# A change to a kernel

A Trainium2 kernel in Tile for eight cores. Each change is traced through the code before it is run; then its result is given, and at the end why.

## The inputs

From the reference program:

~~~python
kernel_name = 'mk_flamingo_gated_d1_seqx_r8_f89165'
~~~

The reference program's inputs, by name, type and shape, before any split over the cores:

~~~text
x: bfloat16 [4, 256, 128]
ctx_1024: bfloat16 [4, 512, 128]
g_xattn: bfloat16 [1]
g_ffn: bfloat16 [1]
L0_xattn_ln_g: bfloat16 [128]
L0_xattn_ln_b: bfloat16 [128]
L0_xattn_cln_g: bfloat16 [128]
L0_xattn_cln_b: bfloat16 [128]
L0_xattn_Wq: bfloat16 [128, 1024]
L0_xattn_Wkv: bfloat16 [128, 128]
L0_xattn_Wo: bfloat16 [1024, 128]
L0_xattn_Wff1: bfloat16 [128, 1024]
L0_xattn_Wff2: bfloat16 [512, 128]
L0_ffn_gate_w: bfloat16 [8, 128]
L0_ffn_correction_bias: bfloat16 [8]
L0_ffn_Wg: bfloat16 [8, 128, 64]
L0_ffn_Wu: bfloat16 [8, 128, 64]
L0_ffn_Wd: bfloat16 [8, 64, 128]
L0_ffn_Wg_s: bfloat16 [128, 64]
L0_ffn_Wu_s: bfloat16 [128, 64]
L0_ffn_Wd_s: bfloat16 [64, 128]
~~~

## The kernel

This version passes the check below.

~~~python
import concourse.tile as tile
from concourse import mybir, bass
F32 = mybir.dt.float32
F16 = mybir.dt.float16
BF = mybir.dt.bfloat16
AF = mybir.ActivationFunctionType
ALU = mybir.AluOpType
ET = mybir.EngineType
EPS = 1e-5
PAD = -1e30
DROP = -3e38
def input_shard_spec():
    return {
        "x": (("core_a", "core_b"), "hbm", None),
        "ctx_1024": (("core_a", "core_b"), None, None),
    }
def kernel(tc, ins, outs):
    nc = tc.nc
    P = 128
    V, A, G, PE = nc.vector, nc.scalar, nc.gpsimd, nc.tensor
    ins = {k: h[tuple(slice(None) for _ in h.shape)] for k, h in ins.items()}
    with tc.sbuf_pool(name="sb", bufs=1) as sb, tc.psum_pool(name="ps", bufs=1) as ps:
        def T(shape, dt, name):
            return sb.tile(shape, dt, name=name)
        def row(n):
            return ins[n].unsqueeze(0)
        with tc.manual_schedule(engines={ET.PE, ET.Activation, ET.DVE, ET.Pool, ET.SP}):
            def load(t, src):
                nc.sync.dma_start(out=t, in_=src)
            x = T([P, 128], BF, "x")
            load(x[:], ins["x"][0])
            ctx = T([P, 4, 128], BF, "ctx")
            ctxv = ins["ctx_1024"][0].rearrange("(p a) c -> p a c", a=4)
            load(ctx[:, 0:2, :], ctxv[:, 0:2, :])
            load(ctx[:, 2:4, :], ctxv[:, 2:4, :])
            wq = T([P, 1024], BF, "wq")
            load(wq[:], ins["L0_xattn_Wq"][:, :])
            gxr = T([2, P], BF, "gxr")
            load(gxr[0:1, :], row("L0_xattn_ln_g"))
            load(gxr[1:2, :], row("L0_xattn_ln_b"))
            gcr = T([2, P], BF, "gcr")
            load(gcr[0:1, :], row("L0_xattn_cln_g"))
            load(gcr[1:2, :], row("L0_xattn_cln_b"))
            wkv = T([P, 128], BF, "wkv")
            load(wkv[:], ins["L0_xattn_Wkv"][:, :])
            wff1 = T([P, 1024], BF, "wff1")
            load(wff1[:], ins["L0_xattn_Wff1"][:, :])
            misc = T([1, 10], BF, "misc")
            load(misc[:, 0:1], row("g_xattn"))
            load(misc[:, 1:2], row("g_ffn"))
            load(misc[:, 2:10], row("L0_ffn_correction_bias"))
            gw = T([8, 128], BF, "gw")
            load(gw[:], ins["L0_ffn_gate_w"][:, :])
            wob = T([P, 8, 128], BF, "wob")
            load(wob[:], ins["L0_xattn_Wo"].rearrange("(j p) c -> p j c", j=8))
            wff2 = T([P, 4, 128], BF, "wff2")
            load(wff2[:], ins["L0_xattn_Wff2"].rearrange("(p a) c -> p a c", a=4))
            wg = T([P, 8, 64], BF, "wg")
            load(wg[:], ins["L0_ffn_Wg"].rearrange("e h i -> h e i"))
            wu = T([P, 8, 64], BF, "wu")
            load(wu[:], ins["L0_ffn_Wu"].rearrange("e h i -> h e i"))
            wsh = T([P, 2, 64], BF, "wsh")
            load(wsh[:, 0, :], ins["L0_ffn_Wg_s"][:, :])
            load(wsh[:, 1, :], ins["L0_ffn_Wu_s"][:, :])
            wd = T([P, 4, 128], BF, "wd")
            load(wd[:], ins["L0_ffn_Wd"].rearrange("e i h -> (e i) h").rearrange("(p a) h -> p a h", a=4))
            wds = T([64, 128], BF, "wds")
            load(wds[:], ins["L0_ffn_Wd_s"][:, :])
            zero = T([P, 512], BF, "zero")
            V.memset(zero[:], 0.0)
            mhalf = T([P, 8], F32, "mhalf")
            V.memset(mhalf[:], -0.5)
            dum = T([P, 1], F32, "dum")
            A.activation(dum[:], mhalf[:, 0:1], AF.Exp)
            ident32 = T([P, P], F32, "ident32")
            G.memset(ident32[:], 1.0)
            G.affine_select(ident32[:], ident32[:], pattern=[[1, P]], compare_op=ALU.is_equal, fill=0.0, base=0, channel_multiplier=-1)
            ident = T([P, P], BF, "ident")
            V.tensor_copy(ident[:], ident32[:])
            ident16 = T([P, P], F16, "ident16")
            V.tensor_copy(ident16[:], ident32[:])
            ones1 = T([1, P], BF, "ones1")
            V.memset(ones1[:], 1.0)
            v1 = T([P, 4, 65], F16, "v1")
            V.memset(v1[:, :, 64:65], 1.0)
            def dummy(d_p, n, cols=512):
                for _ in range(n):
                    PE.matmul(d_p[:, 0:cols], lhsT=zero[:, 0:128], rhs=zero[:, 0:cols], start=True, stop=True)
            d_p = ps.tile([P, 512], F32, name="d_p", tag="proj")
            dummy(d_p, 8)
            st = T([P, 5, 6], F32, "st")
            mv = T([P, 5, 2], F32, "mv")
            vv = T([P, 5], F32, "vv")
            rr = T([P, 5], F32, "rr")
            xh = T([P, 128], F32, "xh")
            ch = T([P, 4, 128], F16, "ch")
            def stats(i, src):
                V.bn_stats(st[:, i, :], src)
                V.bn_aggr(mv[:, i, :], st[:, i, :])
            def rstd(lo, hi, mul, add):
                G.tensor_scalar(vv[:, lo:hi], mv[:, lo:hi, 1], mul, add, op0=ALU.mult, op1=ALU.add)
                G.tensor_tensor(rr[:, lo:hi], vv[:, lo:hi], mhalf[:, lo:hi], op=ALU.pow)
            def chat(a):
                V.tensor_scalar(ch[:, a, :], ctx[:, a, :], mv[:, a, 0:1], rr[:, a:a + 1], op0=ALU.subtract, op1=ALU.mult)
            stats(4, x[:])
            rstd(4, 5, 1.0 + EPS, EPS * EPS)
            stats(0, ctx[:, 0, :])
            stats(1, ctx[:, 1, :])
            rstd(0, 2, 1.0, EPS)
            V.tensor_scalar(xh[:], x[:], mv[:, 4, 0:1], rr[:, 4:5], op0=ALU.subtract, op1=ALU.mult)
            gx_p = ps.tile([P, 2], BF, name="gx_p", tag="sim", bufs=2)
            xT_p = ps.tile([P, P], F32, name="xT_p", tag="sim", bufs=2)
            PE.transpose(gx_p[:], gxr[:], ident[0:2, 0:2])
            PE.transpose(xT_p[:], xh[:], ident32[:])
            gx = T([P, 2], F32, "gx")
            A.copy(gx[:], gx_p[:])
            stats(2, ctx[:, 2, :])
            stats(3, ctx[:, 3, :])
            rstd(2, 4, 1.0, EPS)
            xhi = T([P, P], F16, "xhi")
            xn32 = T([P, P], F32, "xn32")
            xlo = T([P, P], F16, "xlo")
            A.activation(xhi[:], xT_p[:], AF.Identity, scale=gx[:, 0:1], bias=gx[:, 1:2])
            A.activation(xn32[:], xT_p[:], AF.Identity, scale=gx[:, 0:1], bias=gx[:, 1:2])
            G.tensor_tensor(xlo[:], xn32[:], xhi[:], op=ALU.subtract)
            chat(0)
            chat(1)
            qT = T([P, 8, P], F16, "qT")
            kT = T([P, 4, P], F16, "kT")
            cnT = T([P, 4, P], F16, "cnT")
            q_p = ps.tile([P, 8, P], F32, name="q_p", tag="sim", bufs=2)
            gc_p = ps.tile([P, 2], BF, name="gc_p", tag="av", bufs=2)
            cT_p = ps.tile([P, 4, P], F16, name="cT_p", tag="misc")
            k_p = ps.tile([P, 4, P], F32, name="k_p", tag="av", bufs=2)
            fg_p = ps.tile([P, 4, P], F32, name="fg_p", tag="av", bufs=2)
            gc = T([P, 2], F32, "gc")
            wk2 = T([P, 2, 64], BF, "wk2")
            wk2f = wk2[:].rearrange("p a b -> p (a b)")
            def qmm(lo, hi):
                for j in range(lo, hi):
                    PE.matmul(q_p[:, j, :], lhsT=wq[:, j * P:(j + 1) * P], rhs=xhi[:], start=True, stop=True)
            def ff1(f_p, half, xpart, first):
                for a in range(4):
                    wcol = wff1[:, half * 512 + a:half * 512 + 512:4]
                    PE.matmul(f_p[:, a, :], lhsT=wcol, rhs=xpart[:], start=(first and a == 0), stop=not first, skip_group_check=True)
            dummy(d_p, 1)
            PE.transpose(gc_p[:], gcr[:], ident[0:2, 0:2])
            A.copy(gc[:], gc_p[:])
            qmm(0, 2)
            PE.transpose(cT_p[:, 0, :], ch[:, 0, :], ident16[:])
            PE.transpose(cT_p[:, 1, :], ch[:, 1, :], ident16[:])
            qmm(2, 8)
            A.copy(wk2[:], wkv[:, 0:64].unsqueeze(1).broadcast_to([P, 2, 64]))
            V.tensor_scalar(cnT[:, 0:2, :], cT_p[:, 0:2, :], gc[:, 0:1], gc[:, 1:2], op0=ALU.mult, op1=ALU.add)
            PE.matmul(k_p[:, 0:2, :], lhsT=wk2f, rhs=cnT[:, 0:2, :], start=True, stop=True)
            A.copy(qT[:, 0:4, :], q_p[:, 0:4, :])
            A.copy(qT[:, 4:8, :], q_p[:, 4:8, :])
            chat(2)
            chat(3)
            ff1(fg_p, 1, xhi, True)
            V.tensor_copy(kT[:, 0:2, :], k_p[:, 0:2, :])
            PE.transpose(cT_p[:, 2, :], ch[:, 2, :], ident16[:])
            PE.transpose(cT_p[:, 3, :], ch[:, 3, :], ident16[:])
            ff1(fg_p, 1, xlo, False)
            th = T([P, 512], F32, "th")
            A.activation(th[:], fg_p[:].rearrange("p a t -> p (a t)"), AF.Tanh, scale=0.5)
            V.tensor_scalar(cnT[:, 2:4, :], cT_p[:, 2:4, :], gc[:, 0:1], gc[:, 1:2], op0=ALU.mult, op1=ALU.add)
            attn = T([P, 8, 128], F32, "attn")
            ahi = T([P, 8, 128], F16, "ahi")
            alo = T([P, 8, 128], F16, "alo")
            attnT = T([P, 5, 2, P], F16, "attnT")
            attnT32 = T([P, 3, P], F32, "attnT32")
            pt = T([P, 8, 2, 4, P], F16, "pt")
            rinv = T([P, 8, 2], F32, "rinv")
            proj = []
            def sim01(b):
                s_p = ps.tile([P, 2, 2, 2, P], F32, name="s_p", tag="sim", bufs=2)
                for kk in range(2):
                    for j in range(2):
                        for par in range(2):
                            PE.matmul(s_p[:, par, j, kk, :], lhsT=kT[64 * par:64 * par + 64, 2 * b + kk, :],
                                      rhs=qT[64 * par:64 * par + 64, j, :], start=True, stop=True)
                A.activation(pt[:, 0:2, :, 2 * b:2 * b + 2, :].rearrange("p j a k t -> p a j (k t)"),
                             s_p[:].rearrange("p a j k t -> p a j (k t)"), AF.Exp, scale=0.125)
            def sim(j):
                s_p = ps.tile([P, 2, 4, P], F32, name="s_p", tag="sim", bufs=2)
                for kb in range(4):
                    for par in range(2):
                        PE.matmul(s_p[:, par, kb, :], lhsT=kT[64 * par:64 * par + 64, kb, :],
                                  rhs=qT[64 * par:64 * par + 64, j, :], start=True, stop=True)
                A.activation(pt[:, j].rearrange("p a k t -> p (a k t)"), s_p[:].rearrange("p a k t -> p (a k t)"), AF.Exp, scale=0.125)
            def av(j):
                av_p = ps.tile([P, 2, 65], F32, name="av_p", tag="av" if j < 6 else "sim", bufs=2)
                for kb in range(4):
                    for h in range(2):
                        PE.matmul(av_p[:, h, :], lhsT=pt[:, j, h, kb, :], rhs=v1[:, kb, :],
                                  start=(kb == 0 and h == 0), stop=(kb == 3), skip_group_check=True)
                V.reciprocal(rinv[:, j, :], av_p[:, :, 64])
                V.tensor_tensor(attn[:, j].rearrange("p (h d) -> p h d", h=2), av_p[:, :, 0:64], rinv[:, j, :].unsqueeze(2).broadcast_to([P, 2, 64]), op=ALU.mult)
                if j < 5:
                    G.tensor_copy(ahi[:, j], attn[:, j])
                    G.tensor_tensor(alo[:, j], attn[:, j], ahi[:, j], op=ALU.subtract)
            def trans(j):
                if j < 5:
                    aT_p = ps.tile([P, 2, P], F16, name="aT_p", tag="misc")
                    PE.transpose(aT_p[:, 0, :], ahi[:, j, :], ident16[:])
                    PE.transpose(aT_p[:, 1, :], alo[:, j, :], ident16[:])
                    V.tensor_copy(attnT[:, j], aT_p[:])
                else:
                    aT32_p = ps.tile([P, P], F32, name="aT32_p", tag="av", bufs=2)
                    PE.transpose(aT32_p[:], attn[:, j, :], ident32[:])
                    V.tensor_copy(attnT32[:, j - 5], aT32_p[:])
            def oproj(j):
                if j < 5:
                    for h in range(2):
                        PE.matmul(proj[0][:], lhsT=attnT[:, j, h, :], rhs=wob[:, j, :], start=(j == 0 and h == 0), stop=False)
                else:
                    PE.matmul(proj[0][:], lhsT=attnT32[:, j - 5, :], rhs=wo[:, j - 5, :], start=False, stop=(j == 7))
            def ff2(f):
                for a in range(4):
                    PE.matmul(proj[0][:], lhsT=f[:, a * P:(a + 1) * P], rhs=wff2[:, a, :], start=False, stop=False)
            sim01(0)
            fu_p = ps.tile([P, 4, P], F32, name="fu_p", tag="proj")
            PE.matmul(k_p[:, 2:4, :], lhsT=wk2f, rhs=cnT[:, 2:4, :], start=True, stop=True)
            V.tensor_copy(kT[:, 2:4, :], k_p[:, 2:4, :])
            ff1(fu_p, 0, xhi, True)
            ff1(fu_p, 0, xlo, False)
            sim01(1)
            v_p = ps.tile([P, 4, 64], F32, name="v_p", tag="misc")
            for a in range(4):
                PE.matmul(v_p[:, a, :], lhsT=cnT[:, a, :], rhs=wkv[:, 64:128], start=True, stop=True)
            V.tensor_copy(v1[:, :, 0:64], v_p[:])
            sim(2)
            sg = T([P, 512], F32, "sg")
            ff32 = T([P, 512], F32, "ff32")
            V.scalar_tensor_tensor(sg[:], th[:], 1.0, fg_p[:].rearrange("p a t -> p (a t)"), op0=ALU.add, op1=ALU.mult)
            V.scalar_tensor_tensor(ff32[:], sg[:], 0.5, fu_p[:].rearrange("p a t -> p (a t)"), op0=ALU.mult, op1=ALU.mult)
            prm_p = ps.tile([P, 32], F32, name="prm_p", tag="misc")
            PE.matmul(prm_p[:, 0:10], lhsT=ones1[:], rhs=misc[:], start=True, stop=True)
            PE.matmul(prm_p[:, 10:18], lhsT=gw[:], rhs=ident[0:8, 0:8], start=True, stop=True)
            prm = T([P, 18], F32, "prm")
            V.tensor_copy(prm[:], prm_p[:, 0:18])
            avg = T([P, P], F32, "avg")
            G.memset(avg[:], 1.0 / 128)
            sim(3)
            av(0)
            av(1)
            ffhi = T([P, 512], F16, "ffhi")
            fflo = T([P, 512], F16, "fflo")
            tg = T([P, 2], F32, "tg")
            sim(4)
            A.activation(tg[:], prm[:, 0:2], AF.Tanh)
            gm_p = ps.tile([P, 8], F32, name="gm_p", tag="misc")
            PE.matmul(gm_p[:], lhsT=avg[:], rhs=prm[:, 10:18], start=True, stop=True)
            gwc = T([P, 8], F32, "gwc")
            V.tensor_tensor(gwc[:], prm[:, 17:9:-1], gm_p[:, ::-1], op=ALU.subtract)
            av(2)
            sim(5)
            wo = T([P, 3, 128], F32, "wo")
            trans(0)
            av(3)
            G.tensor_copy(ffhi[:], ff32[:])
            sim(6)
            proj.append(ps.tile([P, 128], F32, name="proj_p", tag="proj"))
            oproj(0)
            trans(1)
            av(4)
            G.tensor_copy(wo[:], wob[:, 5:8])
            G.tensor_tensor(fflo[:], ff32[:], ffhi[:], op=ALU.subtract)
            sim(7)
            A.activation(dum[:], mhalf[:, 0:1], AF.Sigmoid)
            oproj(1)
            trans(2)
            av(5)
            ff2(ffhi)
            trans(3)
            av(6)
            oproj(2)
            trans(5)
            oproj(3)
            trans(4)
            av(7)
            trans(6)
            oproj(5)
            oproj(4)
            ff2(fflo)
            oproj(6)
            trans(7)
            oproj(7)
            cbr = T([P, 8], F32, "cbr")
            G.tensor_copy(cbr[:], prm[:, 9:1:-1])
            tg25 = T([P, 1], F32, "tg25")
            G.tensor_scalar(tg25[:], tg[:, 1:2], 2.5, 0.0, op0=ALU.mult, op1=ALU.add)
            proj_p = proj[0]
            gs = T([P, 12], F32, "gs")
            G.memset(gs[:], PAD)
            m1 = T([P, 12], F32, "m1")
            G.memset(m1[:], PAD)
            sfc = T([P, 12], F32, "sfc")
            G.memset(sfc[:], PAD)
            m2 = T([P, 12], F32, "m2")
            G.memset(m2[:], PAD)
            x1 = T([P, 128], F32, "x1")
            V.scalar_tensor_tensor(x1[:], proj_p[:], tg[:, 0:1], x[:], op0=ALU.mult, op1=ALU.add)
            dt_p = ps.tile([P, 512], F32, name="dt_p", tag="sim", bufs=2)
            dummy(dt_p, 2)
            x1T_p = ps.tile([P, P], F32, name="x1T_p", tag="misc")
            PE.transpose(x1T_p[:], x1[:], ident32[:])
            st1 = T([P, 6], F32, "st1")
            mv1 = T([P, 2], F32, "mv1")
            V.bn_stats(st1[:], x1[:])
            V.bn_aggr(mv1[:], st1[:])
            x1T = T([P, P], F32, "x1T")
            V.tensor_copy(x1T[:], x1T_p[:])
            v1e = T([P, 1], F32, "v1e")
            r1 = T([P, 1], F32, "r1")
            G.tensor_scalar(v1e[:], mv1[:, 1:2], 1.0, EPS, op0=ALU.mult, op1=ALU.add)
            G.tensor_tensor(r1[:], v1e[:], mhalf[:, 0:1], op=ALU.pow)
            l_p = ps.tile([P, 8], F32, name="l_p", tag="proj")
            xs_p = ps.tile([64, 2, 128], F32, name="xs_p", tag="misc")
            dummy(dt_p, 2)
            PE.matmul(l_p[:], lhsT=x1T[:], rhs=gwc[:], start=True, stop=True)
            sco = T([P, 8], F32, "sco")
            A.activation(sco[:], l_p[:], AF.Sigmoid, scale=r1[:, 0:1])
            A.activation(dum[:], mhalf[:, 0:1], AF.Silu)
            for b in range(2):
                PE.matmul(xs_p[:, b, :], lhsT=ident32[:, b::2], rhs=x1[:], start=(b == 0), stop=False, skip_group_check=True)
            z = T([P, 128], BF, "z")
            V.tensor_scalar(z[:], x1[:], mv1[:, 0:1], r1[:, 0:1], op0=ALU.subtract, op1=ALU.mult)
            zT_p = ps.tile([P, P], BF, name="zT_p", tag="av", bufs=2)
            PE.transpose(zT_p[:], z[:], ident[:])
            dummy(dt_p, 2)
            sc = T([P, 8], F32, "sc")
            V.tensor_tensor(sc[:], sco[:], cbr[:], op=ALU.add)
            V.tensor_tensor(gs[:, 0:8].rearrange("p (g k) -> p g k", k=2), sc[:, 0::2].unsqueeze(2).broadcast_to([P, 4, 2]),
                            sc[:, 1::2].unsqueeze(2).broadcast_to([P, 4, 2]), op=ALU.add)
            V.max(m1[:, 0:8], gs[:])
            zT = T([P, P], BF, "zT")
            V.tensor_copy(zT[:], zT_p[:])
            gr = T([P, 12], F32, "gr")
            V.match_replace(gr[:], m1[:, 4:12], gs[:], DROP)
            V.scalar_tensor_tensor(sfc[:, 0:8], gr[:, 0:8], -1e38, sc[:], op0=ALU.is_gt, op1=ALU.mult)
            V.max(m2[:, 0:8], sfc[:])
            sr = T([P, 12], F32, "sr")
            V.match_replace(sr[:], m2[:, 4:12], sfc[:], DROP)
            w = T([P, 8, 16], BF, "w")
            ws = T([P, 1], F32, "ws")
            V.scalar_tensor_tensor(w[:, ::-1, :], sr[:, 0:8].unsqueeze(2).broadcast_to([P, 8, 16]), -1e38, sco[:].unsqueeze(2).broadcast_to([P, 8, 16]), op0=ALU.is_gt, op1=ALU.mult, accum_out=ws[:])
            g_p = ps.tile([P, 4, P], F32, name="g_p", tag="sim", bufs=2)
            u_p = ps.tile([P, 4, P], F32, name="u_p", tag="proj")
            sh_p = ps.tile([64, 2, P], F32, name="sh_p", tag="av", bufs=2)
            wgf = wg[:].rearrange("p e i -> p (e i)")
            wuf = wu[:].rearrange("p e i -> p (e i)")
            for a in range(4):
                PE.matmul(g_p[:, a, :], lhsT=wgf[:, a::4], rhs=zT[:], start=True, stop=True)
            for a in range(4):
                PE.matmul(u_p[:, a, :], lhsT=wuf[:, a::4], rhs=zT[:], start=True, stop=True)
            for k in range(2):
                PE.matmul(sh_p[:, k, :], lhsT=wsh[:, k, :], rhs=zT[:], start=True, stop=True)
            si = [T([P, 2, P], BF, "si0"), T([P, 2, P], BF, "si1")]
            for h in range(2):
                A.activation(si[h][:], g_p[:, 2 * h:2 * h + 2], AF.Silu)
            ssi = T([64, P], F32, "ssi")
            A.activation(ssi[:], sh_p[:, 0, :], AF.Silu)
            sus = T([64, P], F32, "sus")
            A.mul(sus[:], sh_p[:, 1, :], tg[0:64, 1:2])
            shh = T([64, P], BF, "shh")
            G.tensor_tensor(shh[:], ssi[:], sus[:], op=ALU.mult)
            hu = [T([P, 2, P], BF, "hu0"), T([P, 2, P], BF, "hu1")]
            for h in range(2):
                V.tensor_tensor(hu[h][:], si[h][:], u_p[:, 2 * h:2 * h + 2], op=ALU.mult)
            cw_p = ps.tile([P, P], F32, name="cw_p", tag="av", bufs=2)
            PE.matmul(cw_p[:], lhsT=w[:].rearrange("p e i -> p (e i)"), rhs=ident[:], start=True, stop=True)
            ws_p = ps.tile([64, 2], F32, name="ws_p", tag="av", bufs=2)
            for b in range(2):
                PE.matmul(ws_p[:, b:b + 1], lhsT=ident32[:, b::2], rhs=ws[:], start=True, stop=True)
            for b in range(2):
                PE.matmul(xs_p[:, b, :], lhsT=shh[:, b::2], rhs=wds[:], start=False, stop=(b == 1), skip_group_check=True)
            dummy(dt_p, 2)
            xs = T([64, 2, 128], F32, "xs")
            A.copy(xs[:], xs_p[:])
            wse = T([64, 2], F32, "wse")
            V.tensor_scalar(wse[:], ws_p[:], 1.0 / 16, 1e-20, op0=ALU.mult, op1=ALU.add)
            rn = T([64, 2], F32, "rn")
            hw = [T([P, 2, P], BF, "hw0"), T([P, 2, P], BF, "hw1")]
            V.tensor_tensor(hw[0][:], hu[0][:], cw_p[:].unsqueeze(1).broadcast_to([P, 2, P]), op=ALU.mult)
            V.tensor_tensor(hw[1][:], hu[1][:], cw_p[:].unsqueeze(1).broadcast_to([P, 2, P]), op=ALU.mult)
            V.reciprocal(wse[:], wse[:])
            G.tensor_tensor(rn[:], wse[:], tg25[0:64, 0:1].broadcast_to([64, 2]), op=ALU.mult)
            ro_p = ps.tile([64, 2, 512], F32, name="ro_p", tag="sim", bufs=2)
            for h in range(2):
                for b in range(2):
                    for a in range(2):
                        PE.matmul(ro_p[:, b, 0:128], lhsT=hw[h][:, a, b::2], rhs=wd[:, 2 * h + a, :], start=(h == 0 and a == 0), stop=(h == 1 and a == 1), skip_group_check=True)
            x2 = T([64, 2, 128], BF, "x2")
            for b in range(2):
                V.scalar_tensor_tensor(x2[:, b, :], ro_p[:, b, 0:128], rn[:, b:b + 1], xs[:, b, :], op0=ALU.mult, op1=ALU.add)
        every = T([64, 8, 256], BF, "every")
        with tc.collective(replica_groups=[list(range(8))], shared_outs=[every[:]], sems=1) as cc:
            (recv,) = cc.sems
            n = cc.remote_dma_broadcast_einops(every[:], x2[:].rearrange("p b c -> p (b c)"), remote_sem=recv, repeat="R p f -> S p R f")
            cc.wait_inc(recv, n, acquire=[every[:]])
        nc.sync.dma_start(out=outs[0][:, :, :].flatten_outer_dims().rearrange("(r p b) c -> p r (b c)", r=8, p=64), in_=every[:])
~~~

## The check

Each version is built for the chip and then run in the instruction-level simulator with its race detector on. The run must end, and the outputs must be finite and agree with the reference within bounds. A version can fail by a data race, a semaphore race, a deadlock, NaN or inf, wrong values, a read of memory that it has not written, or a refusal by the build. The simulator fills memory that was never written with NaN and refuses most reads of bytes that still belong to an earlier tile. Tile gives a tile its slot at its first write; tiles of one tag take their slots in the order in which the code first writes them, while other ready work may be reordered; a deadlock over slots is found when the kernel is built. The race detector takes semaphore waits and drains, with what follows from them, as order. Queue order serves between TensorE's matmuls and transposes, except in the row-tile case below; on another engine it does not order a compute instruction's write after an earlier compute instruction's read, whatever the distance. It also counts as data races, when nothing orders them, two engines on one PSUM bank and 32-partition quadrant, reads included; two matmuls from different row tiles of one tiling mode into one bank and quadrant; and two Pool instructions in which different Q7 cores both read or both write the same 16 partitions, the cores being counted from each operand's start partition. A wait on an engine's compute instruction covers its earlier compute instructions. Most reads of SBUF or PSUM bytes last written under another tensor's name are refused, padding included.

## Change 1, to the kernel above

~~~diff
--- before.py
+++ after.py
@@ -94,19 +94,24 @@
             rr = T([P, 5], F32, "rr")
             xh = T([P, 128], F32, "xh")
             ch = T([P, 4, 128], F16, "ch")
-            def stats(i, src):
-                V.bn_stats(st[:, i, :], src)
-                V.bn_aggr(mv[:, i, :], st[:, i, :])
             def rstd(lo, hi, mul, add):
                 G.tensor_scalar(vv[:, lo:hi], mv[:, lo:hi, 1], mul, add, op0=ALU.mult, op1=ALU.add)
                 G.tensor_tensor(rr[:, lo:hi], vv[:, lo:hi], mhalf[:, lo:hi], op=ALU.pow)
             def chat(a):
                 V.tensor_scalar(ch[:, a, :], ctx[:, a, :], mv[:, a, 0:1], rr[:, a:a + 1], op0=ALU.subtract, op1=ALU.mult)
-            stats(4, x[:])
+            def bn(i, src):
+                V.bn_stats(st[:, i, :], src)
+            def aggr(i):
+                V.bn_aggr(mv[:, i, :], st[:, i, :])
+            bn(4, x[:])
+            aggr(4)
             rstd(4, 5, 1.0 + EPS, EPS * EPS)
-            stats(0, ctx[:, 0, :])
-            stats(1, ctx[:, 1, :])
+            bn(0, ctx[:, 0, :])
+            bn(1, ctx[:, 1, :])
+            aggr(0)
+            aggr(1)
             rstd(0, 2, 1.0, EPS)
+            bn(2, ctx[:, 2, :])
             V.tensor_scalar(xh[:], x[:], mv[:, 4, 0:1], rr[:, 4:5], op0=ALU.subtract, op1=ALU.mult)
             gx_p = ps.tile([P, 2], BF, name="gx_p", tag="sim", bufs=2)
             xT_p = ps.tile([P, P], F32, name="xT_p", tag="sim", bufs=2)
@@ -114,15 +119,14 @@
             PE.transpose(xT_p[:], xh[:], ident32[:])
             gx = T([P, 2], F32, "gx")
             A.copy(gx[:], gx_p[:])
-            stats(2, ctx[:, 2, :])
-            stats(3, ctx[:, 3, :])
+            bn(3, ctx[:, 3, :])
+            aggr(2)
+            aggr(3)
             rstd(2, 4, 1.0, EPS)
             xhi = T([P, P], F16, "xhi")
             xn32 = T([P, P], F32, "xn32")
             xlo = T([P, P], F16, "xlo")
             A.activation(xhi[:], xT_p[:], AF.Identity, scale=gx[:, 0:1], bias=gx[:, 1:2])
-            A.activation(xn32[:], xT_p[:], AF.Identity, scale=gx[:, 0:1], bias=gx[:, 1:2])
-            G.tensor_tensor(xlo[:], xn32[:], xhi[:], op=ALU.subtract)
             chat(0)
             chat(1)
             qT = T([P, 8, P], F16, "qT")
@@ -147,23 +151,24 @@
             PE.transpose(gc_p[:], gcr[:], ident[0:2, 0:2])
             A.copy(gc[:], gc_p[:])
             qmm(0, 2)
+            A.copy(wk2[:], wkv[:, 0:64].unsqueeze(1).broadcast_to([P, 2, 64]))
+            A.copy(qT[:, 0:2, :], q_p[:, 0:2, :])
             PE.transpose(cT_p[:, 0, :], ch[:, 0, :], ident16[:])
             PE.transpose(cT_p[:, 1, :], ch[:, 1, :], ident16[:])
             qmm(2, 8)
-            A.copy(wk2[:], wkv[:, 0:64].unsqueeze(1).broadcast_to([P, 2, 64]))
             V.tensor_scalar(cnT[:, 0:2, :], cT_p[:, 0:2, :], gc[:, 0:1], gc[:, 1:2], op0=ALU.mult, op1=ALU.add)
             PE.matmul(k_p[:, 0:2, :], lhsT=wk2f, rhs=cnT[:, 0:2, :], start=True, stop=True)
-            A.copy(qT[:, 0:4, :], q_p[:, 0:4, :])
-            A.copy(qT[:, 4:8, :], q_p[:, 4:8, :])
+            A.activation(xn32[:], xT_p[:], AF.Identity, scale=gx[:, 0:1], bias=gx[:, 1:2])
+            G.tensor_tensor(xlo[:], xn32[:], xhi[:], op=ALU.subtract)
+            A.copy(kT[:, 1, :], k_p[:, 1, :])
+            A.copy(qT[:, 2:4, :], q_p[:, 2:4, :])
             chat(2)
             chat(3)
             ff1(fg_p, 1, xhi, True)
-            V.tensor_copy(kT[:, 0:2, :], k_p[:, 0:2, :])
+            V.tensor_copy(kT[:, 0, :], k_p[:, 0, :])
             PE.transpose(cT_p[:, 2, :], ch[:, 2, :], ident16[:])
             PE.transpose(cT_p[:, 3, :], ch[:, 3, :], ident16[:])
             ff1(fg_p, 1, xlo, False)
-            th = T([P, 512], F32, "th")
-            A.activation(th[:], fg_p[:].rearrange("p a t -> p (a t)"), AF.Tanh, scale=0.5)
             V.tensor_scalar(cnT[:, 2:4, :], cT_p[:, 2:4, :], gc[:, 0:1], gc[:, 1:2], op0=ALU.mult, op1=ALU.add)
             attn = T([P, 8, 128], F32, "attn")
             ahi = T([P, 8, 128], F16, "ahi")
@@ -213,15 +218,18 @@
             def oproj(j):
                 if j < 5:
                     for h in range(2):
-                        PE.matmul(proj[0][:], lhsT=attnT[:, j, h, :], rhs=wob[:, j, :], start=(j == 0 and h == 0), stop=False)
+                        PE.matmul(proj[0][:], lhsT=attnT[:, j, h, :], rhs=wob[:, j, :], start=False, stop=False)
                 else:
                     PE.matmul(proj[0][:], lhsT=attnT32[:, j - 5, :], rhs=wo[:, j - 5, :], start=False, stop=(j == 7))
-            def ff2(f):
+            def ff2(f, first):
                 for a in range(4):
-                    PE.matmul(proj[0][:], lhsT=f[:, a * P:(a + 1) * P], rhs=wff2[:, a, :], start=False, stop=False)
+                    PE.matmul(proj[0][:], lhsT=f[:, a * P:(a + 1) * P], rhs=wff2[:, a, :], start=(first and a == 0), stop=False)
             sim01(0)
+            th = T([P, 512], F32, "th")
+            A.activation(th[:], fg_p[:].rearrange("p a t -> p (a t)"), AF.Tanh, scale=0.5)
             fu_p = ps.tile([P, 4, P], F32, name="fu_p", tag="proj")
             PE.matmul(k_p[:, 2:4, :], lhsT=wk2f, rhs=cnT[:, 2:4, :], start=True, stop=True)
+            V.tensor_copy(qT[:, 4:8, :], q_p[:, 4:8, :])
             V.tensor_copy(kT[:, 2:4, :], k_p[:, 2:4, :])
             ff1(fu_p, 0, xhi, True)
             ff1(fu_p, 0, xlo, False)
@@ -229,12 +237,16 @@
             v_p = ps.tile([P, 4, 64], F32, name="v_p", tag="misc")
             for a in range(4):
                 PE.matmul(v_p[:, a, :], lhsT=cnT[:, a, :], rhs=wkv[:, 64:128], start=True, stop=True)
-            V.tensor_copy(v1[:, :, 0:64], v_p[:])
-            sim(2)
             sg = T([P, 512], F32, "sg")
             ff32 = T([P, 512], F32, "ff32")
             V.scalar_tensor_tensor(sg[:], th[:], 1.0, fg_p[:].rearrange("p a t -> p (a t)"), op0=ALU.add, op1=ALU.mult)
             V.scalar_tensor_tensor(ff32[:], sg[:], 0.5, fu_p[:].rearrange("p a t -> p (a t)"), op0=ALU.mult, op1=ALU.mult)
+            ffhi = T([P, 512], F16, "ffhi")
+            fflo = T([P, 512], F16, "fflo")
+            G.tensor_copy(ffhi[:], ff32[:])
+            G.tensor_tensor(fflo[:], ff32[:], ffhi[:], op=ALU.subtract)
+            V.tensor_copy(v1[:, :, 0:64], v_p[:])
+            sim(2)
             prm_p = ps.tile([P, 32], F32, name="prm_p", tag="misc")
             PE.matmul(prm_p[:, 0:10], lhsT=ones1[:], rhs=misc[:], start=True, stop=True)
             PE.matmul(prm_p[:, 10:18], lhsT=gw[:], rhs=ident[0:8, 0:8], start=True, stop=True)
@@ -245,45 +257,41 @@
             sim(3)
             av(0)
             av(1)
-            ffhi = T([P, 512], F16, "ffhi")
-            fflo = T([P, 512], F16, "fflo")
             tg = T([P, 2], F32, "tg")
             sim(4)
-            A.activation(tg[:], prm[:, 0:2], AF.Tanh)
             gm_p = ps.tile([P, 8], F32, name="gm_p", tag="misc")
             PE.matmul(gm_p[:], lhsT=avg[:], rhs=prm[:, 10:18], start=True, stop=True)
             gwc = T([P, 8], F32, "gwc")
             V.tensor_tensor(gwc[:], prm[:, 17:9:-1], gm_p[:, ::-1], op=ALU.subtract)
+            proj.append(ps.tile([P, 128], F32, name="proj_p", tag="proj"))
+            ff2(ffhi, True)
             av(2)
+            wo = T([P, 3, 128], F32, "wo")
+            G.tensor_copy(wo[:], wob[:, 5:8])
             sim(5)
-            wo = T([P, 3, 128], F32, "wo")
+            ff2(fflo, False)
             trans(0)
             av(3)
-            G.tensor_copy(ffhi[:], ff32[:])
             sim(6)
-            proj.append(ps.tile([P, 128], F32, name="proj_p", tag="proj"))
             oproj(0)
             trans(1)
             av(4)
-            G.tensor_copy(wo[:], wob[:, 5:8])
-            G.tensor_tensor(fflo[:], ff32[:], ffhi[:], op=ALU.subtract)
             sim(7)
             A.activation(dum[:], mhalf[:, 0:1], AF.Sigmoid)
+            A.activation(tg[:], prm[:, 0:2], AF.Tanh)
             oproj(1)
             trans(2)
             av(5)
-            ff2(ffhi)
+            oproj(2)
             trans(3)
             av(6)
-            oproj(2)
             trans(5)
             oproj(3)
+            av(7)
             trans(4)
-            av(7)
             trans(6)
             oproj(5)
             oproj(4)
-            ff2(fflo)
             oproj(6)
             trans(7)
             oproj(7)
@@ -369,8 +377,8 @@
             hu = [T([P, 2, P], BF, "hu0"), T([P, 2, P], BF, "hu1")]
             for h in range(2):
                 V.tensor_tensor(hu[h][:], si[h][:], u_p[:, 2 * h:2 * h + 2], op=ALU.mult)
-            cw_p = ps.tile([P, P], F32, name="cw_p", tag="av", bufs=2)
-            PE.matmul(cw_p[:], lhsT=w[:].rearrange("p e i -> p (e i)"), rhs=ident[:], start=True, stop=True)
+            cw_p = ps.tile([P, P], BF, name="cw_p", tag="av", bufs=2)
+            PE.transpose(cw_p[:], w[:].rearrange("p e i -> p (e i)"), ident[:])
             ws_p = ps.tile([64, 2], F32, name="ws_p", tag="av", bufs=2)
             for b in range(2):
                 PE.matmul(ws_p[:, b:b + 1], lhsT=ident32[:, b::2], rhs=ws[:], start=True, stop=True)
@@ -380,10 +388,10 @@
             xs = T([64, 2, 128], F32, "xs")
             A.copy(xs[:], xs_p[:])
             wse = T([64, 2], F32, "wse")
-            V.tensor_scalar(wse[:], ws_p[:], 1.0 / 16, 1e-20, op0=ALU.mult, op1=ALU.add)
             rn = T([64, 2], F32, "rn")
             hw = [T([P, 2, P], BF, "hw0"), T([P, 2, P], BF, "hw1")]
             V.tensor_tensor(hw[0][:], hu[0][:], cw_p[:].unsqueeze(1).broadcast_to([P, 2, P]), op=ALU.mult)
+            V.tensor_scalar(wse[:], ws_p[:], 1.0 / 16, 1e-20, op0=ALU.mult, op1=ALU.add)
             V.tensor_tensor(hw[1][:], hu[1][:], cw_p[:].unsqueeze(1).broadcast_to([P, 2, P]), op=ALU.mult)
             V.reciprocal(wse[:], wse[:])
             G.tensor_tensor(rn[:], wse[:], tg25[0:64, 0:1].broadcast_to([64, 2]), op=ALU.mult)
~~~

### Trace

1. Hunks in order.
   - Stats hunk: `stats` becomes `bn` and `aggr`; `bn(2)` moves ahead of the `xh` write. Touches `st`, `mv`.
   - `xn32` and `xlo` move from before `chat(0)` to after the first `k_p` matmul. `xT_p` (tag sim) is read longer.
   - `wk2` moves up; `q_p` is evacuated in three parts, 0:2 and 2:4 on ScalarE and 4:8 on VectorE; `k_p` blocks 0 and 1 go to VectorE and ScalarE.
   - `th` moves after `sim01(0)`.
   - `ff2` opens the `proj_p` group and `oproj(0)` loses its start.
   - `v1` moves after `sg`/`ff32`; `ffhi`, `fflo`, `wo` move earlier, `tg` later; the tail order of trans, oproj and av changes.
   - `cw_p` becomes a BF transpose; `wse` moves between the `hw` products.

2. Stats. Is each `mv` slice made before its use? `aggr(4)` precedes `rstd(4, 5, ...)`, `aggr(0)` and `aggr(1)` precede `rstd(0, 2, ...)`, and `aggr(2)`, `aggr(3)` precede `rstd(2, 4, ...)`. Every `bn(i)` precedes its `aggr(i)` and writes only `st[:, i, :]`. `bn(2)` reads `ctx[:, 2, :]`, which the second load fills. Same arithmetic, and Tile supplies the waits.

3. Tag sim, two slots of 4 KiB (two banks each). First writes: `gx_p` slot 0, `xT_p` slot 1, `q_p` slot 0 once `A.copy(gx[:], gx_p[:])` is done, `s_p` of `sim01(0)` slot 1 once `xn32` is done, `s_p` of `sim01(1)` slot 0 once all `q_p` readers are done. Can the longer life of `xT_p` close a cycle? ScalarE's order is gx, xhi, gc, wk2, qT 0:2, xn32, kT 1, qT 2:4, Exp of `sim01(0)`. The entries before `xn32` need `gc_p` and `qmm(0, 2)`, both earlier on TensorE than `sim01(0)`. `ff1(fg_p, 1, xlo, False)` waits on Pool's `xlo`, then on `xn32`; the same chain, no return edge.

4. `sim01(1)` needs `V.tensor_copy(qT[:, 4:8, :], q_p[:, 4:8, :])`. On VectorE that follows `cnT[:, 2:4, :]`, which needs the `cT_p` transposes 2 and 3, all before `sim01(0)` on TensorE. The next VectorE entry, `kT[:, 2:4, :]`, needs the second `k_p` matmul, placed between `sim01(0)` and `sim01(1)`. It runs forward.

5. Banks of `q_p`: each j is 512 bytes, so j 0 to 3 are the first bank and 4 to 7 the second. `A.copy(qT[:, 0:2, :], q_p[:, 0:2, :])` reads the first bank while `qmm(2, 8)` writes j=2, 3 there. These are two engines on one bank of one tile; Tile serializes such a pair in written order, so TensorE holds j=2 until the copy completes. That copy needs only `qmm(0, 2)` and earlier ScalarE work, so no cycle. The start flag of j=2 clears bits, not data, as the Trainium skill's PSUM page states. The later 2:4 read (ScalarE) and 4:8 read (VectorE) are in different banks.

6. `k_p` is one bank: 4 x 512 bytes. `A.copy(kT[:, 1, :], k_p[:, 1, :])` and `V.tensor_copy(kT[:, 0, :], k_p[:, 0, :])` both read it. Is anything ordering them? There is no data dependence: VectorE reaches its copy after `chat(2)` and `chat(3)`, which wait on Pool's `rstd(2, 4)`, not on ScalarE's copy. The PSUM page counts reads against reads as a collision. What remains is Tile's bank tracking, which serializes any same-bank pair of two engines within a tensor, without an exception for reads. `k_p` is one tensor, so a wait on ScalarE goes in front of VectorE's copy. ScalarE's copy waits for the `k_p` matmul and for `xn32`, neither behind that VectorE copy. Ordered, and this is the place where the verdict depends most on that tracking.

7. The second `k_p` matmul (2:4) writes the bank after both reads; `sim01(0)` already needs `kT` 0 and 1. `sim01(0)` reads `qT` j=0, 1 and `kT` 0, 1, all written. Its two row tiles (par 0 and 1) write banks 2048 bytes apart, so no row-tile clash. `sim(2)`, `sim(3)` use `qT` 2:4; `sim(4)` on uses 4:8; all written earlier.

8. Tag av: `gc_p`, `k_p`, `fg_p` keep their first-write order. `fg_p` is read by `th` on ScalarE and then by `sg`, which consumes `th`, so those reads are ordered. `av(0)` takes the slot of `k_p`, `av(1)` that of `fg_p`; the last readers are VectorE copies written earlier.

9. Tag misc, one slot: `cT_p`, `v_p`, `prm_p`, `gm_p`, then the `aT_p` tiles. `prm_p` needs `V.tensor_copy(v1[:, :, 0:64], v_p[:])`, now behind `sg` and `ff32`. Those need `th` (ScalarE, after Exp of `sim01(0)`) and `fu_p` (TensorE, before `sim01(1)`). Both lie before `prm_p` on TensorE. `sim(2)` between them does not depend on `v1`.

10. Tag proj: `d_p`, `fu_p`, `proj_p`. The first write of `proj_p` is now `ff2(ffhi, True)`, needing `fu_p` released by `ff32` and Pool's `ffhi`. Pool order is ffhi, fflo, avg, ahi(0), alo(0); `avg` feeds the earlier `gm_p` matmul and waits on nothing later. Group: a=0 has start, a=1 to 3 add, then `ff2(fflo, False)`, then `oproj` 0, 1, 2, 3, 5, 4, 6, 7 with start False. No other start hits that bank in between; other tags own other banks. The last, `oproj(7)`, carries stop. The sum has the same terms, in another order.

11. Tail. Each `oproj(j)` follows `trans(j)`: 0, 1, 2, 3, 5, 4, 6, 7 hold. `wo` is written before `oproj(5)`. `av(7)` ahead of `trans(4)` uses tag sim, whose slot frees with Exp 7; VectorE's order follows TensorE's. `aT_p` for 4 waits on the copy of `trans(3)`, already behind. `tg` is written before `x1` and `tg25` in program order; `prm` is complete.

12. `cw_p` as BF transpose: `w` is BF [128, 8*16], `ident` is BF, output BF, dtypes equal. Old value was w.T times identity, so the result is identical. The PSUM page places 2-byte transpose output correctly at unit step and even runs that start on a 4-byte boundary: 128 elements from the start of a bank qualify. `V.tensor_tensor(hw[0][:], hu[0][:], cw_p...)` has one PSUM input, and a bf16 read is legal. The first-write order of `zT_p`, `sh_p`, `cw_p`, `ws_p` is unchanged.

13. `wse` after `hw[0]` still precedes `V.reciprocal(wse[:], wse[:])` and Pool's `rn`. `ws_p` is in the other av slot from `cw_p`. Nothing new is unwritten.

14. Weighing: no slot cycle, no stale read and no wrong group flag was found. The riskiest new access is the VectorE read `k_p[:, 0, :]` beside ScalarE's `k_p[:, 1, :]` in one bank; Tile's same-bank serialization within the tensor closes it. If that tracking skipped read pairs, a bank race would be the first failure. The forecast is a pass.

Verdict before the run: it passes the check (chance of passing: 84 in 100).

### Result

The version passed the check.

## Why change 1 passed

A near version read memory that it had not written, or went out of bounds:

~~~text
concourse.bass_interp.WorkerFailure: Worker process crashed during simulation: 1 (exit code 1), 3 (exit code 1), 4 (exit code 1), 5 (exit code 1), 6 (exit code 1), 7 (exit code 1), 8 (exit code 1)
Worker 1 raised RuntimeError: Attempt to read data for sbuf tensor xn32_196 (id: 38) accessed memory that's uninitialized
(The other workers' errors are in this exception's `raised`, and on stderr.)
~~~

From that version to this one:

~~~diff
--- before.py
+++ after.py
@@ -128,5 +128,4 @@
             xlo = T([P, P], F16, "xlo")
             A.activation(xhi[:], xT_p[:], AF.Identity, scale=gx[:, 0:1], bias=gx[:, 1:2])
-            G.tensor_tensor(xlo[:], xn32[:], xhi[:], op=ALU.subtract)
             chat(0)
             chat(1)
@@ -161,4 +160,5 @@
             PE.matmul(k_p[:, 0:2, :], lhsT=wk2f, rhs=cnT[:, 0:2, :], start=True, stop=True)
             A.activation(xn32[:], xT_p[:], AF.Identity, scale=gx[:, 0:1], bias=gx[:, 1:2])
+            G.tensor_tensor(xlo[:], xn32[:], xhi[:], op=ALU.subtract)
             A.copy(kT[:, 1, :], k_p[:, 1, :])
             A.copy(qT[:, 2:4, :], q_p[:, 2:4, :])
~~~

The place most easily broken is the moved pair around `xn32`. It now has one writer, `A.activation(xn32[:], xT_p[:], AF.Identity, ...)`, written after the first `k_p` matmul, and one reader, `G.tensor_tensor(xlo[:], xn32[:], xhi[:], op=ALU.subtract)`, on the next line. The rule comes from the code's written order together with the message. Tile takes a read's producer from accesses already written, so a reader that precedes its writer in the text gets no wait for it.

The near version had the subtraction at its old place before `chat(0)`, while the activation had already moved down. Its run stopped with "Attempt to read data for sbuf tensor xn32_196 (id: 38) accessed memory that's uninitialized". The two listed hunks move only that subtraction, to just below the activation, so Pool waits for ScalarE.

`xlo` still precedes `ff1(fg_p, 1, xlo, False)`, its first use. `xT_p` keeps its sim slot until `xn32` is done, and `sim01(0)` needs that slot later. ScalarE's entries up to `xn32` depend on nothing after `sim01(0)`, so the slot cycle does not form. `kT` blocks 0 and 1 are read from one `k_p` bank by two engines; the tracking of same-bank pairs within one tensor likely orders them, and the run reported no race.

The trace in hindsight. Step 3 came closest: it follows `xlo` back to `xn32` and closes the slot cycle. No step states outright that the activation stands above the subtraction, the one order that the near version broke; step 13's "Nothing new is unwritten" covers it only as a summary.

Step 8 is false at "the last readers are VectorE copies": the last reader of `fg_p` is `V.scalar_tensor_tensor(sg[:], ...)`. It is also on VectorE and written before `av(1)`, so the closing stands.

Step 14 left a doubt whether the tracking orders two reads of one bank. The pass shows that this checker saw no race there; it settles nothing about the chip.

To carry over. When a producer and its consumer on another engine are moved down a Tile kernel, check for each moved write that every reader of what it writes still stands below it in the text.
